# A change to a kernel

A Trainium2 kernel in raw Bass. Each change is traced through the code before it is run; then its result is given, and at the end why.

## The inputs

From the reference program:

~~~python
kernel_name = 'mk_xattn_ffn_d2_seqx_r2_65d3b3'
~~~

The reference program's inputs, by name, type and shape:

~~~text
x: float32 [16, 100, 512]
ctx_1024: float32 [16, 722, 512]
mask_BxS2_bf0: bool [16, 722]
mask_BxS2_bk1: bool [16, 722]
L0_xattn_wq: float32 [512, 512]
L0_xattn_wk: float32 [512, 512]
L0_xattn_wv: float32 [512, 512]
L0_xattn_wo: float32 [512, 512]
L0_xattn_bo: float32 [512]
L0_ffn_norm_w: float32 [512]
L0_ffn_gate_w: float32 [8, 512]
L0_ffn_gate_b: float32 [8]
L0_ffn_mlp1_w: float32 [8, 1024, 512]
L0_ffn_mlp1_b: float32 [8, 1024]
L0_ffn_mlp2_w: float32 [8, 512, 512]
L0_ffn_mlp2_b: float32 [8, 512]
L1_xattn_U_w: float32 [512, 512]
L1_xattn_D_param: float32 [1, 512]
L1_ffn_wg: float32 [512, 8]
L1_ffn_W1: float32 [8, 512, 2048]
L1_ffn_b1: float32 [8, 2048]
L1_ffn_W2: float32 [8, 2048, 512]
L1_ffn_b2: float32 [8, 512]
~~~

## The kernel

This version passes the check below. Parts that the changes do not touch are left out, as marked.

~~~python
from contextlib import ExitStack
import numpy as np
# ... lines 3 to 8 stand in the diff
ACT = mybir.ActivationFunctionType
AX = mybir.AxisListType
P = 128
BATCH, Q, D = 16, 100, 512
KEYS = 722
KH = KEYS // 2
KTILES = -(-KEYS // P)
KLAST = KEYS - (KTILES - 1) * P
DC = D // P
HEADS, HD = 16, 32
HPC = P // HD
TOKENS = BATCH * Q
GROUPS = 4
GT = TOKENS // GROUPS
BPG = BATCH // GROUPS
E = 8
INNER0 = 512
F1 = 2048
BLK = 256
TOP0 = 2
BLOCKS0 = E + (TOP0 * TOKENS - E) // BLK
SLOTS0 = BLOCKS0 * BLK
COUNTS0 = -(-TOKENS // BLK)
CAP1 = int(TOKENS / E * 1.25) + 1
SLOTS1 = E * BLK
LN_EPS = 1e-5
RMS_EPS = float(np.finfo(np.float32).eps)
SCALE = HD ** -0.5
LIMIT, ALPHA = 7.0, 1.702
LOWEST = -3.0e38
FLOOR = -1.0e38
NW = -(-INNER0 // P)
class Chain:
    def __init__(self, eng, sem):
        self.eng, self.sem, self.value = eng, sem, 0
    def __call__(self, ins):
        self.value += 1
        ins.then_inc(self.sem, 1)
        self.eng.wait_ge(self.sem, self.value)
# ... lines 48 to 60 stand in the diff
    with Scope(nc, "const") as s:
        loaded = s.sem("loaded")
        zeroed = s.sem("zeroed")
        pool_made = s.sem("pool_made")
        with nc.Block() as block:
            @block.sync
            def _(sp):
                sp.dma_start(k.x[:, :, :], io["x"]).then_inc(loaded, 16)
                sp.dma_start(k.scale_row[:, :], io["d_param"]).then_inc(loaded, 16)
                sp.wait_ge(loaded, 32)
            @block.gpsimd
            def _(pool):
                step = Chain(pool, pool_made)
                step(pool.memset(k.ident[:, :], 1.0))
                step(pool.affine_select(out=k.ident[:, :], in_=k.ident[:, :], compare_op=ALU.is_equal, fill=0.0,
# ... lines 76 to 85 left out
            def _(dve):
                dve.wait_ge(pool_made, 6)
                dve.tensor_copy(k.ramp[:, :], k.ramp_i[:, :]).then_inc(zeroed, 1)
                dve.wait_ge(zeroed, 1)
def layer_norm_stats(dve, step, x, tmp, stats_done):
    with dve.Fori(0, BATCH) as b:
        dve.bn_stats(tmp.stats[:, bass.ds(b, 1), :].rearrange("p a s -> p (a s)"),
                     x[:, bass.ds(b, 1), :].rearrange("p a d -> p (a d)")).then_inc(stats_done, 1)
# ... lines 94 to 96 left out
    step(dve.tensor_tensor(tmp.mean[:, :], even_mean, odd_mean, ALU.add))
    step(dve.tensor_scalar(tmp.mean[:, :], tmp.mean[:, :], 0.5, None, ALU.mult))
    step(dve.tensor_tensor(tmp.a[:, :], even_mean, odd_mean, ALU.subtract))
    step(dve.tensor_tensor(tmp.a[:, :], tmp.a[:, :], tmp.a[:, :], ALU.mult))
    step(dve.tensor_tensor(tmp.var[:, :], even_m2, odd_m2, ALU.add))
    step(dve.tensor_scalar(tmp.var[:, :], tmp.var[:, :], 1.0 / D, None, ALU.mult))
    step(dve.scalar_tensor_tensor(tmp.var[:, :], tmp.a[:, :], 0.25, tmp.var[:, :], ALU.mult, ALU.add))
def inverse_root(dve, step, act_ready, act_done, act_count, root, value, inv, tmp):
    dve.nop().then_inc(act_ready, 1)
    dve.wait_ge(act_done, act_count)
    step(dve.reciprocal(inv[:, :], root[:, :]))
    step(dve.tensor_tensor(tmp[:, :], inv[:, :], inv[:, :], ALU.mult))
# ... lines 109 to 122 left out
def norm_and_project(nc, io, k, name, weight, out_t, finish):
    with Scope(nc, name) as s:
        n = NormBuffers(s)
        w = s.sb("w", [P, DC, D])
        rows = s.sb("rows", [Q, 2, D])
        rows_t = s.sb("rows_t", [P, DC, TOKENS])
        turned = s.ps("turned", [P, 2, D])
        acc = s.ps("acc", [P, DC, D])
        w_loaded, stats_done, own = s.sem("w_loaded"), s.sem("stats_done"), s.sem("own")
        root_ask, root_done = s.sem("root_ask"), s.sem("root_done")
        norm_done, turn_done = s.sem("norm_done"), s.sem("turn_done")
        turned_free = s.sem("turned_free")
        proj_done, acc_free = s.sem("proj_done"), s.sem("acc_free")
        with nc.Block() as block:
            @block.sync
            def _(sp):
                sp.dma_start(w[:, :, :], io[weight]).then_inc(w_loaded, 16)
            @block.vector
            def _(dve):
# ... lines 142 to 145 left out
                with dve.Fori(0, BATCH // 2) as i:
                    for half in range(2):
                        b = 2 * i + half
                        dve.wait_ge(turn_done, b + 1)
                        dve.tensor_scalar(rows[:, half, :], row(k.x, b), n.mean[:, bass.ds(b, 1)],
                                          n.inv[:, bass.ds(b, 1)], ALU.subtract, ALU.mult).then_inc(norm_done, 1)
# ... lines 152 to 170 left out
            def _(pe):
                pe.sem_inc(turn_done, 2)
                with pe.Fori(0, BATCH // 2) as i:
                    for half in range(2):
# ... lines 175 to 177 left out
                        for c in range(DC):
                            mm = pe.transpose(turned[:, half, c * Q:(c + 1) * Q],
# ... lines 180 to 182 left out
                with pe.Fori(0, GROUPS) as g:
                    pe.wait_ge(turned_free, 2 + BPG + g * BPG)
                    for m in range(DC):
                        pe.wait_ge(acc_free, g * DC + (m + 1))
                        for c in range(DC):
                            mm = pe.matmul(acc[:, m, 0:GT], w[:, c, m * P:(m + 1) * P],
# ... lines 189 to 192 left out
def first_attention(nc, io, k, q_t):
# ... lines 194 to 197 left out
    with Scope(nc, "xattn0") as s:
# ... lines 199 to 213 left out
        turned = s.ps("turned", [P, 2, D])
# ... lines 215 to 221 left out
        turn_done, probs_t_ready, values_done = s.sem("turn_done"), s.sem("probs_t_ready"), s.sem("values_done")
# ... lines 223 to 227 left out
        with nc.Block() as block:
            @block.sync
            def _(sp):
                def load(b, half):
                    sp.dma_start(ctx_t[:, half, :, :], io["ctx_t"][bass.ds(b, 1)].rearrange("a p c n -> p (a c) n"))\
                      .then_inc(ctx_loaded[half], 16)
# ... lines 234 to 252 left out
            def _(pool):
                def place_heads(b, half):
                    for j in range(HPC):
                        rows32 = slice(HD * j, HD * (j + 1))
                        dst = q_head[rows32, half, :, :].rearrange("p (m j) q -> p j m q", j=HPC)[:, j, :, :]
# ... lines 258 to 282 left out
            def _(pe):
                def make_chunk(c, before, half):
                    pe.wait_ge(proj_out, before + 1)
                    if c < K_CHUNKS:
                        m, side = divmod(c, 2)
# ... lines 288 to 303 left out
                def turn(g, h):
                    pe.wait_ge(probs_ready, g + 1)
                    pe.wait_ge(probs_t_ready, g + 1)
                    for t in range(KTILES):
                        n = P if t < KTILES - 1 else KLAST
                        mm = pe.transpose(turned[0:n, t // 3, t % 3 * Q:(t % 3 + 1) * Q],
                                          probs[:, h % 2, t * P:t * P + n], k.ident[0:Q, 0:Q])
                    mm.then_inc(turn_done, 1)
# ... lines 312 to 415 left out
                def copy_turned(g, h):
                    dve.wait_ge(turn_done, g + 3)
                    dve.wait_ge(values_done, g + 1)
                    dve.tensor_copy(probs_t[:, h % 2, :, :].rearrange("p (s t) q -> p s (t q)", s=2),
                                    turned[:, :, 0:3 * Q]).then_inc(probs_t_ready, 1)
# ... lines 421 to 450 left out
        rows = s.sb("rows", [Q, 2, D])
        h = s.sb("h", [Q, 2, D]) if rms else rows
        weight = s.sb("weight", [Q, D])
        rows_t = s.sb("rows_t", [P, 2, DC, Q])
        turned = s.ps("turned", [P, 2, D])
        acc = s.ps("acc", [P, 2, D])
        w_loaded, stats_done, own = s.sem("w_loaded"), s.sem("stats_done"), s.sem("own")
        root_ask, root_done = s.sem("root_ask"), s.sem("root_done")
        norm_done, h_done, turn_done = s.sem("norm_done"), s.sem("h_done"), s.sem("turn_done")
# ... lines 460 to 464 left out
            def _(sp):
                sp.dma_start(w[:, :, :], io[gate]).then_inc(w_loaded, 16)
                sp.dma_start(weight[:, :], io["norm_w"].partition_broadcast(Q)).then_inc(w_loaded, 16)
# ... lines 468 to 534 left out
                def turn(b, half):
                    pe.wait_ge(h_done if rms else norm_done, b + 1)
                    pe.wait_ge(turned_out, b + 1)
                    for c in range(DC):
                        mm = pe.transpose(turned[:, half, c * Q:(c + 1) * Q], h[:, half, c * P:(c + 1) * P],
                                          k.ident[0:Q, 0:Q])
                    mm.then_inc(turn_done, 1)
# ... lines 542 to 561 left out
        self.block_expert = s.sb("block_expert", [1, BLOCKS0], I32)
# ... lines 563 to 569 left out
        left = s.sb("left", [Q, BATCH, E])
        same = s.sb("same", [Q, BATCH, E])
        peak = [s.sb(f"peak{i}", [Q, BATCH]) for i in range(2)]
        first = s.sb("first", [Q, BATCH])
# ... lines 574 to 577 left out
        blocks = s.sb("blocks", [Q, E])
# ... lines 579 to 588 left out
        loaded, own, ask_exp, exp_done = s.sem("loaded"), s.sem("own"), s.sem("ask_exp"), s.sem("exp_done")
# ... lines 590 to 592 left out
            def _(sp):
                if bias is not None:
                    sp.dma_start(gate_bias[:, :], io[bias].partition_broadcast(Q)).then_inc(loaded, 16)
            @block.gpsimd
            def _(pool):
                pool.iota(token_i[:, :], [[Q, BATCH]], base=0, channel_multiplier=1).then_inc(token_made, 1)
            @block.tensor
            def _(pe):
                pe.wait_ge(hot_ready, 1)
                flat = both[:, :, :].rearrange("p b e -> p (b e)")
                before = earlier[:, 0:BATCH, :].rearrange("p b e -> p (b e)")
                pe.matmul(rank[0:Q, 0:BATCH * E], k.before[0:Q, 0:Q], flat, start=True, stop=False)
                pe.matmul(rank[0:Q, 0:BATCH * E], k.ones[0:Q, 0:Q], before, start=False, stop=True)
                pe.matmul(totals[0:Q, 0:E], k.ones[0:Q, 0:Q], earlier[:, BATCH, :],
                          start=True, stop=True).then_inc(ranked, 1)
            @block.scalar
            def _(act):
                act.wait_ge(ask_exp, 1)
                if top == 2:
                    act.activation(a[:, :], b_[:, :], ACT.Exp).then_inc(exp_done, 1)
                else:
                    act.activation(t[:, :, :], left[:, :, :], ACT.Exp).then_inc(exp_done, 1)
# ... lines 615 to 707 left out
            def _(pool):
                for b in range(BATCH):
                    for i in range(top):
                        pool.indirect_dma_start(slots, bass.IndirectOffsetOnAxis(ap=r.send[i][:, b:b + 1], axis=0),
                                                h_all[:, b, :], None).then_inc(sent, 16)
                pool.wait_ge(sent, 16 * BATCH * top)
def gather_outputs(nc, io, k, r, name, top, outputs, out_bias, out):
    with Scope(nc, name) as s:
        bias = s.sb("bias", [E, D])
        got = s.sb("got", [Q, 2, top, D])
        share_t = s.sb("share_t", [E, 2, Q])
        turned = s.ps("turned", [P, 2, D])
        biased = s.ps("biased", [P, 2, D])
        loaded, fetched = s.sem("loaded"), s.sems("fetched", 2)
        turn_done, share_ready, bias_done = s.sem("turn_done"), s.sem("share_ready"), s.sem("bias_done")
        added, own, stored = s.sem("added"), s.sem("own"), s.sem("stored")
        with nc.Block() as block:
            @block.sync
            def _(sp):
                sp.dma_start(bias[:, :], io[out_bias]).then_inc(loaded, 16)
                if out is not None:
                    for b in range(BATCH):
                        sp.wait_ge(added, 2 + b + 1)
                        sp.dma_start(out[b], k.x[:, b, :]).then_inc(stored, 16)
                    sp.wait_ge(stored, 16 * BATCH)
            @block.gpsimd
            def _(pool):
                for b in range(BATCH):
                    pool.wait_ge(added, b + 1)
                    for i in range(top):
                        pool.indirect_dma_start(got[:, b % 2, i, :], None, outputs,
                                                bass.IndirectOffsetOnAxis(ap=r.slot[i][:, b:b + 1], axis=0))\
                            .then_inc(fetched[b % 2], 16)
            @block.tensor
            def _(pe):
                pe.wait_ge(loaded, 16)
                for b in range(BATCH):
                    pe.wait_ge(share_ready, b + 1)
                    pe.transpose(turned[0:E, b % 2, 0:Q], r.share[:, b, :], k.ident[0:Q, 0:Q]).then_inc(turn_done, 1)
                    pe.wait_ge(share_ready, b + 3)
                    pe.wait_ge(added, b + 1)
                    pe.matmul(biased[0:Q, b % 2, :], share_t[:, b % 2, :], bias[:, :],
                              start=True, stop=True).then_inc(bias_done, 1)
            @block.scalar
            def _(act):
                act.sem_inc(share_ready, 2)
                for b in range(BATCH):
                    act.wait_ge(turn_done, b + 1)
                    if b >= 2:
                        act.wait_ge(bias_done, b - 1)
                    act.activation(share_t[:, b % 2, :], turned[0:E, b % 2, 0:Q], ACT.Copy).then_inc(share_ready, 1)
            @block.vector
            def _(dve):
                step = Chain(dve, own)
                dve.sem_inc(added, 2)
                for b in range(BATCH):
# ... lines 764 to 766 left out
                    for i in range(top):
                        ins = dve.scalar_tensor_tensor(k.x[:, b, :], got[:, b % 2, i, :], r.weight[i][:, b:b + 1],
# ... lines 769 to 774 left out
def second_attention(nc, io, k, up_t):
    CHUNKS = 2 * DC
    OWN = 4
    with Scope(nc, "xattn1") as s:
# ... lines 779 to 794 left out
        turned = s.ps("turned", [P, 2, D])
# ... lines 796 to 798 left out
        own, exp_done, turn_done, probs_t_ready = s.sem("own"), s.sem("exp_done"), s.sem("turn_done"), s.sem("probs_t_ready")
        up_ready = s.sem("up_ready")
        mixed_done, x_added, prepared = s.sem("mixed_done"), s.sem("x_added"), s.sem("prepared")
        with nc.Block() as block:
            @block.sync
            def _(sp):
# ... lines 805 to 807 left out
                def load(b, half):
                    rows = io["ctx"][bass.ds(b, 1)].rearrange("a n d -> (a n) d")
                    sp.dma_start(ctx[:, half, 0:KTILES - 1, :],
                                 rows[0:KEYS - KLAST, :].rearrange("(t p) d -> p t d", p=P)).then_inc(ctx_loaded[half], 16)
                    sp.dma_start(ctx[0:KLAST, half, KTILES - 1, :], rows[KEYS - KLAST:KEYS, :])\
                      .then_inc(ctx_loaded[half], 16)
# ... lines 814 to 828 left out
            def _(pe):
                def make_uq(c, b, half):
                    m, side = divmod(c, 2)
                    pe.wait_ge(uq_out, CHUNKS * b + (c + 1))
                    for d in range(DC):
                        mm = pe.matmul(hid[:, c % 2, 0:KH], wu[:, d, m * P:(m + 1) * P],
                                       ctx_t[:, half, d, side * KH:(side + 1) * KH], start=(d == 0), stop=(d == DC - 1))
                    mm.then_inc(uq_done, 1)
                def make_scores(b, half):
                    pe.wait_ge(uq_out, CHUNKS * b + (CHUNKS + 2))
                    pe.wait_ge(peak_ready, b + 1)
                    for side in range(2):
                        for d in range(DC):
                            mm = pe.matmul(scores[0:Q, side, 0:KH], up_now[:, half, d, :],
                                           uq_t[:, half, d, side * KH:(side + 1) * KH], start=(d == 0), stop=(d == DC - 1))
                    mm.then_inc(scores_done, 1)
                def turn(b, half):
                    pe.wait_ge(exp_done, b + 2)
                    pe.wait_ge(probs_t_ready, b + 1)
                    for t in range(KTILES):
                        n = P if t < KTILES - 1 else KLAST
                        mm = pe.transpose(turned[0:n, t // 3, t % 3 * Q:(t % 3 + 1) * Q],
                                          probs[:, half, t * P:t * P + n], k.ident[0:Q, 0:Q])
                    mm.then_inc(turn_done, 1)
                def mix(b, half):
# ... lines 854 to 856 left out
                    for t in range(KTILES):
                        n = P if t < KTILES - 1 else KLAST
                        mm = pe.matmul(mixed[0:Q, half, :], probs_t[0:n, half, t, :], ctx[0:n, half, t, :],
# ... lines 860 to 874 left out
                pe.sem_inc(mixed_done, 2)
                pe.sem_inc(turn_done, 2)
# ... lines 877 to 889 left out
            def _(pool):
                def bring(b, half):
                    pool.tensor_copy(up_now[:, half, :, :], up_t[:, :, bass.ds(b * Q, Q)]).then_inc(up_ready, 1)
                bring(0, 0)
                bring(1, 1)
                with pool.Fori(0, BATCH // 2 - 1) as i:
                    for half in range(2):
                        b = 2 * i + half
                        pool.wait_ge(scores_done, b + 1)
                        bring(b + 2, half)
            @block.scalar
            def _(act):
                def take_uq(c, b, half):
                    m, side = divmod(c, 2)
# ... lines 904 to 906 left out
                def exponentials(b, half):
                    act.wait_ge(own, OWN * b + 3)
                    act.wait_ge(turn_done, b + 1)
                    act.activation(probs[:, half, :], masked[:, :], ACT.Exp, bias=neg_peak[:, half:half + 1],
                                   accum_out=total[:, half:half + 1]).then_inc(exp_done, 1)
                act.sem_inc(uq_out, 2)
# ... lines 913 to 920 left out
                with act.Fori(0, BATCH // 2 - 1) as i:
# ... lines 922 to 925 left out
            def _(dve):
                def softmax_start(b, half):
                    one = slice(half, half + 1)
                    dve.tensor_scalar(hide[:, half, :], row(masks, b), LOWEST, None, ALU.mult).then_inc(own, 1)
                    dve.wait_ge(scores_done, b + 1)
                    dve.wait_ge(own, OWN * b + 1)
                    dve.wait_ge(exp_done, b + 1)
                    dve.tensor_tensor(masked[:, :].rearrange("p (s n) -> p s n", s=2), scores[0:Q, :, 0:KH],
                                      hide[:, half, :].rearrange("p (s n) -> p s n", s=2), ALU.add).then_inc(own, 1)
                    dve.wait_ge(own, OWN * b + 2)
                    dve.tensor_reduce(peak[:, one], masked[:, :], AX.X, ALU.max).then_inc(peak_ready, 1)
                    dve.wait_ge(peak_ready, b + 2)
                    dve.tensor_scalar(neg_peak[:, one], peak[:, one], FLOOR, -1.0, ALU.max, ALU.mult).then_inc(own, 1)
                def batch(b, half, more):
                    dve.wait_ge(turn_done, b + 3)
                    dve.wait_ge(mixed_done, b + 1)
                    dve.tensor_copy(probs_t[:, half, :, :].rearrange("p (s t) q -> p s (t q)", s=2),
                                    turned[:, :, 0:3 * Q]).then_inc(probs_t_ready, 1)
                    dve.reciprocal(inv_total[:, half:half + 1], total[:, half:half + 1]).then_inc(own, 1)
                    dve.wait_ge(own, OWN * b + OWN)
                    dve.wait_ge(mixed_done, b + 3)
                    dve.scalar_tensor_tensor(row(k.x, b), mixed[0:Q, half, :], inv_total[:, half:half + 1], row(k.x, b),
                                             ALU.mult, ALU.add).then_inc(x_added, 1)
                    if more:
                        softmax_start(b + 1, 1 - half)
                dve.sem_inc(peak_ready, 1)
                dve.sem_inc(exp_done, 1)
                dve.sem_inc(probs_t_ready, 1)
                dve.sem_inc(x_added, 2)
                dve.memset(turned[:, :, :], 0.0).then_inc(prepared, 1)
                dve.wait_ge(prepared, 1)
                dve.wait_ge(w_loaded, 32)
                softmax_start(0, 0)
                with dve.Fori(0, BATCH // 2 - 1) as i:
                    for half in range(2):
                        batch(2 * i + half, half, True)
# ... lines 962 to 1149 stand in the diff
    with ExitStack() as whole:
        def sb(name, shape, dt=F32):
            return whole.enter_context(nc.sbuf_tensor(name, shape, dt))
        k = Keep()
        k.x = sb("x", [Q, BATCH, D])
        k.ident = sb("ident", [P, P])
        k.ones = sb("ones", [P, P])
        k.before = sb("before", [P, P])
# ... lines 1158 to 1162 left out
        with nc.sbuf_tensor("q_t", [P, DC, TOKENS], F32) as q_t:
            norm_and_project(nc, io, k, "queries", "wq", q_t,
                             lambda dve, out, acc, m: dve.tensor_scalar(out, acc, SCALE, None, ALU.mult))
            first_attention(nc, io, k, q_t)
        if stop > 1:
            with Scope(nc, "ffn0") as s:
                r = Routing(s, TOP0)
                with Scope(nc, "ffn0h") as sh:
                    h_all = sh.sb("h_all", [Q, BATCH, D])
# ... lines 1172 to 1178 stand in the diff
                norm_and_project(nc, io, k, "up", "u", up_t,
                                 lambda dve, out, acc, m: dve.tensor_scalar(out, acc, 0.0, k.scale_row[:, m:m + 1],
                                                                            ALU.max, ALU.mult))
                second_attention(nc, io, k, up_t)
        if stop > 3:
            with Scope(nc, "ffn1") as s:
                r = Routing(s, 1)
                with Scope(nc, "ffn1h") as sh:
                    h_all = sh.sb("h_all", [Q, BATCH, D])
# ... lines 1188 to 1194 stand in the diff
                d = s.sem("d")
                with nc.Block() as block:
                    @block.sync
                    def _(sp):
                        for b in range(BATCH):
                            sp.dma_start(io["out"][b], k.x[:, b, :]).then_inc(d, 16)
                        sp.wait_ge(d, 16 * BATCH)
# ... lines 1202 to 1207 stand in the diff
        "ctx": a["ctx_1024"],
        "ctx_t": a["ctx_1024"].transpose(0, 2, 1).reshape(BATCH, DC, P, KEYS).transpose(0, 2, 1, 3),
        "mask": a["mask_BxS2_bk1"].reshape(BATCH * KEYS),
# ... lines 1211 to 1225 stand in the diff
    import concourse.bacc as bacc
    from concourse.bass_utils import run_bass_kernel_spmd as run
    arrays = {f"in_{n}": np.ascontiguousarray(v) for n, v in lay_out({n: np.asarray(v) for n, v in inputs.items()}).items()}
    nc = bacc.Bacc("TRN2", target_bir_lowering=False, num_devices=1)
    io = {n[3:]: nc.dram_tensor(n, v.shape, mybir.dt.from_np(v.dtype), kind="ExternalInput").ap() for n, v in arrays.items()}
    io["slots0"] = nc.dram_tensor("slots0", [SLOTS0, D], F32, kind="Internal").ap()
    io["results0"] = nc.dram_tensor("results0", [SLOTS0, D], F32, kind="Internal").ap()
    io["slots1"] = nc.dram_tensor("slots1", [SLOTS1 + TOKENS, D], F32, kind="Internal").ap()
    io["results1"] = nc.dram_tensor("results1", [SLOTS1, D], F32, kind="Internal").ap()
    io["out"] = nc.dram_tensor("out", [BATCH, Q, D], F32, kind="ExternalOutput").ap()
    build(nc, io)
    got = run(nc, [arrays], core_ids=[0])
    return got.results[0]["out"]
~~~

## The check

Each version is built for the chip and then run in the instruction-level simulator with its race detector on. The run must end, and the outputs must be finite and agree with the reference within bounds. A version can fail by a data race, a semaphore race, a deadlock, NaN or inf, wrong values, a read of memory that it has not written, or a refusal by the build. The simulator fills memory that was never written with NaN and refuses most reads of bytes that still belong to an earlier tile. The race detector takes semaphore waits and drains, with what follows from them, as order. Queue order serves between TensorE's matmuls and transposes, except in the row-tile case below; on another engine it does not order a compute instruction's write after an earlier compute instruction's read, whatever the distance. It also counts as data races, when nothing orders them, two engines on one PSUM bank and 32-partition quadrant, reads included; two matmuls from different row tiles of one tiling mode into one bank and quadrant; and two Pool instructions in which different Q7 cores both read or both write the same 16 partitions, the cores being counted from each operand's start partition. A wait on an engine's compute instruction covers its earlier compute instructions. Most reads of SBUF or PSUM bytes last written under another tensor's name are refused, padding included.

## Change 1, to the kernel above

~~~diff
--- before.py
+++ after.py
@@ -3,6 +3,7 @@
 import concourse.bass as bass
 from concourse import mybir
 F32 = mybir.dt.float32
+F32R = mybir.dt.float32r
 I32 = mybir.dt.int32
 U8 = mybir.dt.uint8
 ALU = mybir.AluOpType
@@ -48,13 +49,15 @@
 class Scope(ExitStack):
     def __init__(self, nc, name):
         super().__init__()
-        self.nc, self.stage = nc, name
+        self.nc, self.stage, self.signals = nc, name, []
+        self.callback(lambda: nc.clear_and_free_semaphores(self.signals) if self.signals else None)
     def sb(self, name, shape, dt=F32):
         return self.enter_context(self.nc.sbuf_tensor(f"{self.stage}_{name}", shape, dt))
     def ps(self, name, shape, dt=F32):
         return self.enter_context(self.nc.psum_tensor(f"{self.stage}_{name}", shape, dt))
     def sem(self, name):
-        return self.enter_context(self.nc.semaphore(f"{self.stage}_{name}"))
+        self.signals.append(self.nc.alloc_semaphore(f"{self.stage}_{name}"))
+        return self.signals[-1]
     def sems(self, name, n):
         return [self.sem(f"{name}{i}") for i in range(n)]
 def load_constants(nc, io, k):
@@ -962,188 +965,235 @@
                 batch(BATCH - 2, 0, True)
                 batch(BATCH - 1, 1, False)
                 dve.wait_ge(x_added, 2 + BATCH)
-def experts(nc, io, k, name, blocks, chunks, block_expert, hidden_step):
-    gated = block_expert is not None
+def times(pe, out, left, right, first, last):
+    (lh, ll), (rh, rl) = left, right
+    pe.matmul(out, lh, rh, start=first, stop=False)
+    pe.matmul(out, lh, rl, start=False, stop=False)
+    return pe.matmul(out, ll, rh, start=False, stop=last)
+def high(act, dst, src, func=ACT.Copy):
+    return act.activation(dst, src, func)
+def low(eng, dst, src, upper):
+    return eng.tensor_tensor(dst, src, upper.bitcast(F32), ALU.subtract)
+def experts(nc, io, ident, name, blocks, gated, block_expert):
     PAIRS = NW if gated else F1 // P // 2
     TILES = PAIRS if gated else 2 * PAIRS
-    W2_SLOTS = 2 if gated else 1
+    OUTS = TILES // 2
+    CH = PAIRS + OUTS
+    RING = CH if CH <= 8 else 8
+    assert CH % RING == 0
+    LAPS = CH // RING
+    POOLS = (1, 4) if gated else (0, 3, 6)
+    W = 2 * D
     with Scope(nc, name) as s:
-        w1 = s.sb("w1", [P, 2, DC, 2 * PAIRS * P])
-        w2 = s.sb("w2", [P, W2_SLOTS, TILES, D])
-        b1 = s.sb("b1", [P, 2, 2 * PAIRS])
-        rows = s.sb("rows", [P, 2, 2, D])
-        rows_t = s.sb("rows_t", [P, 2, DC, BLK])
-        hidden_act = s.sb("hidden_act", [P, 2, TILES, BLK])
-        y = s.sb("y", [P, 2, 2, D])
+        raw = s.sb("raw", [P, RING, W])
+        upper = s.sb("upper", [P, RING, W], F32R)
+        lower = s.sb("lower", [P, RING, W], F32R)
+        b1 = s.sb("b1", [P, blocks, 2 * PAIRS])
+        rows = s.sb("rows", [P, 2, D])
+        rows_h, rows_l = (s.sb(n, [P, DC, BLK], F32R) for n in ("rows_h", "rows_l"))
+        act_h, act_l = (s.sb(n, [P, TILES, BLK], F32R) for n in ("act_h", "act_l"))
+        act_f = s.sb("act_f", [P, 2, 2 * BLK])
+        y = s.sb("y", [P, 2, D])
         if gated:
             glu, lin, sig = (s.sb(n, [P, 2, BLK]) for n in ("glu", "lin", "sig"))
         hidden = s.ps("hidden", [P, 4, 2, BLK])
         turned = s.ps("turned", [P, DC, BLK])
         out = s.ps("out", [P, 2, D])
-        rows_loaded, w1_loaded, w2_loaded = s.sems("rows_loaded", 2), s.sems("w1_loaded", 2), s.sems("w2_loaded", 2)
-        turn_done, rows_t_ready, hidden_done = s.sem("turn_done"), s.sem("rows_t_ready"), s.sem("hidden_done")
-        hidden_free, act_ready, out_done = s.sem("hidden_free"), s.sem("act_ready"), s.sem("out_done")
-        y_ready, stored = s.sem("y_ready"), s.sems("stored", 2)
-        glu_ready, sig_ready, own = s.sem("glu_ready"), s.sem("sig_ready"), s.sem("own")
-        slots, results, W1, W2, B1 = (io[n + name[-1]] for n in ("slots", "results", "w1_", "w2_", "b1_"))
+        b1_loaded, rows_loaded, raw_loaded = s.sem("b1_loaded"), s.sem("rows_loaded"), s.sems("raw_loaded", RING)
+        upper_ready, lower_ready = s.sems("upper_ready", RING), s.sems("lower_ready", RING)
+        chunk_done, turn_done = s.sem("chunk_done"), s.sem("turn_done")
+        rows_h_ready, rows_l_ready = s.sem("rows_h_ready"), s.sem("rows_l_ready")
+        hidden_free, act_made, act_h_ready, act_ready = (
+            s.sem("hidden_free"), s.sem("act_made"), s.sem("act_h_ready"), s.sem("act_ready"))
+        y_ready, stored, glu_ready, sig_ready, own = (
+            s.sem("y_ready"), s.sem("stored"), s.sem("glu_ready"), s.sem("sig_ready"), s.sem("own"))
+        slots, results, weights, biases = (io[n + name[-1]] for n in ("slots", "results", "chunks", "b1_"))
+        def used(j, c):
+            return j * LAPS + (c // RING + 1)
+        def ahead(j, c):
+            return (j, c + RING) if c + RING < CH else (j + 1, c + RING - CH)
+        def each_ahead(j, last, do):
+            for c in range(CH):
+                nj, nc_ = ahead(j, c)
+                if not (last and nj is not j):
+                    do(nj, nc_)
         with nc.Block() as block:
             @block.sync
             def _(sp):
-                def load(j, half, first):
-                    if not first:
-                        sp.wait_ge(turn_done, j - 1)
-                    sp.dma_start(rows[:, half, :, :], slots[bass.ds(j * BLK, BLK), :].rearrange("(t p) d -> p t d", p=P))\
-                      .then_inc(rows_loaded[half], 16)
+                def load(j):
+                    sp.wait_ge(turn_done, j + 1)
+                    sp.dma_start(rows[:, :, :], slots[bass.ds(j * BLK, BLK), :].rearrange("(t p) d -> p t d", p=P))\
+                      .then_inc(rows_loaded, 16)
                     e = j
                     if gated:
                         e = sp.value_load(block_expert[0:1, bass.ds(j, 1)], min_val=0, max_val=E - 1)
-                    if not first:
-                        sp.wait_ge(hidden_done, (j - 1) * PAIRS)
-                    sp.dma_start(w1[:, half, :, :], W1[bass.ds(e, 1)].rearrange("a p c f -> p (a c) f"))\
-                      .then_inc(w1_loaded[half], 16)
-                    if not first:
-                        sp.wait_ge(hidden_free, (j - 1) * PAIRS + 4)
-                    sp.dma_start(b1[:, half, :], B1[bass.ds(e, 1)].rearrange("a p f -> p (a f)"))\
-                      .then_inc(w1_loaded[half], 16)
-                    if gated:
-                        load_w2(e, j, half, first)
-                    elif not (first and half == 0):
-                        load_w2(j - 1, j - 1, 1 - half, first)
-                def load_w2(e, j, half, first):
-                    if not first:
-                        sp.wait_ge(out_done, 2 * (j - 1) if gated else 2 * j)
-                    sp.dma_start(w2[:, half % W2_SLOTS, :, :], W2[bass.ds(e, 1)].rearrange("a p c d -> p (a c) d"))\
-                      .then_inc(w2_loaded[half], 16)
-                load(0, 0, True)
-                load(1, 1, True)
-                with sp.Fori(1, blocks // 2) as i:
-                    for half in range(2):
-                        load(2 * i + half, half, False)
-                if not gated:
-                    load_w2(blocks - 1, blocks - 1, 1, False)
+                    for c in range(CH):
+                        sp.wait_ge(lower_ready[c % RING], used(j, c))
+                        sp.dma_start(raw[:, c % RING, :], weights[bass.ds(e, 1), c].rearrange("a p w -> p (a w)"))\
+                          .then_inc(raw_loaded[c % RING], 16)
+                if gated:
+                    with sp.Fori(0, blocks) as j:
+                        e = sp.value_load(block_expert[0:1, bass.ds(j, 1)], min_val=0, max_val=E - 1)
+                        sp.dma_start(b1[:, bass.ds(j, 1), :].rearrange("p a f -> p (a f)"),
+                                     biases[bass.ds(e, 1)].rearrange("a p f -> p (a f)")).then_inc(b1_loaded, 16)
+                else:
+                    sp.dma_start(b1[:, :, :], biases.rearrange("e p f -> p e f")).then_inc(b1_loaded, 16 * blocks)
+                with sp.Fori(0, blocks) as j:
+                    load(j)
             @block.tensor
             def _(pe):
-                def uses(j, half):
-                    return (j - half) * 8 + 16
-                def make_hidden(j, half):
-                    pe.wait_ge(rows_t_ready, j + 2)
-                    pe.wait_ge(w1_loaded[half], 2 * uses(j, half))
+                def turn(j):
+                    pe.wait_ge(rows_loaded, 16 * j + 16)
+                    pe.wait_ge(rows_l_ready, j + 1)
+                    for t in range(2):
+                        for d in range(DC):
+                            mm = pe.transpose(turned[:, d, t * P:(t + 1) * P], rows[:, t, d * P:(d + 1) * P],
+                                              ident[:, :])
+                    mm.then_inc(turn_done, 1)
+                def block_of(j, last):
+                    pe.wait_ge(rows_l_ready, j + 2)
                     for c in range(PAIRS):
+                        w_h, w_l = (w[:, c % RING, :].rearrange("p (s d f) -> p s d f", s=2, d=DC) for w in (upper, lower))
+                        pe.wait_ge(lower_ready[c % RING], used(j, c) + 1)
                         pe.wait_ge(hidden_free, j * PAIRS + (c + 1))
                         for side in range(2):
-                            f = (side * PAIRS + c if gated else 2 * c + side) * P
                             for d in range(DC):
-                                mm = pe.matmul(hidden[:, c % 4, side, :], w1[:, half, d, f:f + P], rows_t[:, half, d, :],
-                                               start=(d == 0), stop=(d == DC - 1))
-                        mm.then_inc(hidden_done, 1)
-                def turn(j, half):
-                    pe.wait_ge(rows_loaded[half], uses(j, half))
-                    pe.wait_ge(rows_t_ready, j + 1)
-                    for t in range(2):
-                        for d in range(DC):
-                            mm = pe.transpose(turned[:, d, t * P:(t + 1) * P], rows[:, half, t, d * P:(d + 1) * P],
-                                              k.ident[:, :])
-                    mm.then_inc(turn_done, 1)
-                def make_out(j, half):
-                    pe.wait_ge(act_ready, j * TILES + TILES)
-                    pe.wait_ge(w2_loaded[half], uses(j, half))
-                    for t in range(2):
-                        pe.wait_ge(y_ready, 2 * j + (t + 1))
-                        for c in range(TILES):
-                            mm = pe.matmul(out[:, t, :], hidden_act[:, half, c, t * P:(t + 1) * P],
-                                           w2[:, half % W2_SLOTS, c, :], start=(c == 0), stop=(c == TILES - 1))
-                        mm.then_inc(out_done, 1)
-                turn(0, 0)
-                make_hidden(0, 0)
-                turn(1, 1)
-                with pe.Fori(0, blocks // 2 - 1) as i:
-                    for half in (1, 0):
-                        j = 2 * i + (2 - half)
-                        make_hidden(j, half)
-                        turn(j + 1, 1 - half)
-                        make_out(j - 1, 1 - half)
-                make_hidden(blocks - 1, 1)
-                make_out(blocks - 2, 0)
-                make_out(blocks - 1, 1)
+                                mm = times(pe, hidden[:, c % 4, side, :], (w_h[:, side, d, :], w_l[:, side, d, :]),
+                                           (rows_h[:, d, :], rows_l[:, d, :]), d == 0, d == DC - 1)
+                        mm.then_inc(chunk_done, 1)
+                    if not last:
+                        turn(j + 1)
+                    pe.wait_ge(y_ready, 2 * j + 2)
+                    for o in range(OUTS):
+                        c = PAIRS + o
+                        w_h, w_l = (w[:, c % RING, :].rearrange("p (s d) -> p s d", s=2) for w in (upper, lower))
+                        pe.wait_ge(lower_ready[c % RING], used(j, c) + 1)
+                        pe.wait_ge(act_ready, j * PAIRS + (2 * o + 2 if gated else o + 3))
+                        for t in range(2):
+                            for side in range(2):
+                                f, cols = 2 * o + side, slice(t * P, (t + 1) * P)
+                                mm = times(pe, out[:, t, :], (act_h[:, f, cols], act_l[:, f, cols]),
+                                           (w_h[:, side, :], w_l[:, side, :]), f == 0, f == TILES - 1)
+                        mm.then_inc(chunk_done, 1)
+                pe.sem_inc(chunk_done, RING)
+                pe.sem_inc(turn_done, 1)
+                turn(0)
+                with pe.Fori(0, blocks - 1) as j:
+                    block_of(j, False)
+                block_of(blocks - 1, True)
+            def make_lower(eng, j, c):
+                eng.wait_ge(upper_ready[c % RING], used(j, c))
+                low(eng, lower[:, c % RING, :], raw[:, c % RING, :], upper[:, c % RING, :])\
+                    .then_inc(lower_ready[c % RING], 1)
+            @block.gpsimd
+            def _(pool):
+                def mine(j, c):
+                    if c % RING in POOLS:
+                        make_lower(pool, j, c)
+                for c in POOLS:
+                    pool.sem_inc(lower_ready[c], 1)
+                for c in range(RING):
+                    mine(0, c)
+                with pool.Fori(0, blocks - 1) as j:
+                    each_ahead(j, False, mine)
+                each_ahead(blocks - 1, True, mine)
             @block.scalar
             def _(act):
-                def copy_turned(j, half):
-                    act.wait_ge(turn_done, j + 1)
-                    act.activation(rows_t[:, half, :, :], turned[:, :, :], ACT.Copy).then_inc(rows_t_ready, 1)
-                def hidden_part(j, half):
-                    for c in range(PAIRS):
-                        n = j * PAIRS + c
-                        if gated:
+                def make_upper(j, c):
+                    act.wait_ge(raw_loaded[c % RING], 16 * used(j, c))
+                    act.wait_ge(chunk_done, j * CH + (c + 1))
+                    high(act, upper[:, c % RING, :], raw[:, c % RING, :]).then_inc(upper_ready[c % RING], 1)
+                def copy_turned(j):
+                    act.wait_ge(turn_done, j + 2)
+                    high(act, rows_h[:, :, :], turned[:, :, :]).then_inc(rows_h_ready, 1)
+                def block_of(j, last):
+                    for c in range(CH):
+                        if c < PAIRS and gated:
                             act.wait_ge(glu_ready, j * PAIRS + (c + 1))
                             act.activation(sig[:, c % 2, :], glu[:, c % 2, :], ACT.Sigmoid, scale=ALPHA).then_inc(sig_ready, 1)
-                        else:
-                            if c == 0:
-                                act.wait_ge(w1_loaded[half], 2 * ((j - half) * 8 + 16))
-                            act.wait_ge(hidden_done, j * PAIRS + (c + 1))
+                        elif c < PAIRS:
+                            act.wait_ge(chunk_done, j * CH + (c + 1 + RING))
+                            act.wait_ge(act_ready, j * PAIRS + (c + 1))
                             for side in range(2):
                                 f = 2 * c + side
-                                ins = act.activation(hidden_act[:, half, f, :], hidden[:, c % 4, side, :], ACT.Gelu,
-                                                     bias=b1[:, half, f:f + 1]).then_inc(act_ready, 1)
-                            act.wait_ge(act_ready, j * TILES + (2 * c + 2))
-                            act.sem_inc(hidden_free, 1)
-                def take_out(j, half, first):
-                    if not first:
-                        act.wait_ge(stored[half], (j - half) * 8)
+                                act.activation(act_f[:, c % 2, side * BLK:(side + 1) * BLK], hidden[:, c % 4, side, :],
+                                               ACT.Gelu, bias=b1[:, bass.ds(j, 1), f]).then_inc(act_made, 1)
+                        nj, nc_ = ahead(j, c)
+                        if not (last and nj is not j):
+                            make_upper(nj, nc_)
+                        if c == PAIRS - 1 and not last:
+                            copy_turned(j + 1)
+                    act.wait_ge(stored, 16 * j + 16)
+                    act.wait_ge(chunk_done, j * CH + (CH + RING))
                     for t in range(2):
-                        act.wait_ge(out_done, 2 * j + (t + 1))
-                        act.activation(y[:, half, t, :], out[:, t, :], ACT.Copy).then_inc(y_ready, 1)
+                        act.activation(y[:, t, :], out[:, t, :], ACT.Copy).then_inc(y_ready, 1)
                     act.wait_ge(y_ready, 2 * j + 4)
-                    act.dma_start(results[bass.ds(j * BLK, BLK), :].rearrange("(t p) d -> p t d", p=P), y[:, half, :, :])\
-                       .then_inc(stored[half], 16)
-                act.sem_inc(rows_t_ready, 1)
+                    act.dma_start(results[bass.ds(j * BLK, BLK), :].rearrange("(t p) d -> p t d", p=P), y[:, :, :])\
+                       .then_inc(stored, 16)
                 act.sem_inc(y_ready, 2)
+                act.sem_inc(stored, 16)
                 if not gated:
-                    act.sem_inc(hidden_free, 4)
-                copy_turned(0, 0)
-                hidden_part(0, 0)
-                copy_turned(1, 1)
-                hidden_part(1, 1)
-                copy_turned(2, 0)
-                take_out(0, 0, True)
-                hidden_part(2, 0)
-                copy_turned(3, 1)
-                take_out(1, 1, True)
-                with act.Fori(1, blocks // 2 - 1) as i:
-                    for half in (1, 0):
-                        j = 2 * i + (2 - half)
-                        hidden_part(j, half)
-                        copy_turned(j + 1, 1 - half)
-                        take_out(j - 1, 1 - half, False)
-                hidden_part(blocks - 1, 1)
-                take_out(blocks - 2, 0, False)
-                take_out(blocks - 1, 1, False)
-                for half in range(2):
-                    act.wait_ge(stored[half], 16 * (blocks // 2))
+                    act.wait_ge(b1_loaded, 16 * blocks)
+                for c in range(RING):
+                    make_upper(0, c)
+                copy_turned(0)
+                with act.Fori(0, blocks - 1) as j:
+                    block_of(j, False)
+                block_of(blocks - 1, True)
+                act.wait_ge(stored, 16 * blocks + 16)
             @block.vector
             def _(dve):
+                def mine(j, c):
+                    if c % RING not in POOLS:
+                        make_lower(dve, j, c)
+                def split_turned(j):
+                    dve.wait_ge(rows_h_ready, j + 1)
+                    low(dve, rows_l[:, :, :], turned[:, :, :], rows_h[:, :, :]).then_inc(rows_l_ready, 1)
+                def block_of(j, last):
+                    for c in range(CH):
+                        one = c % 2
+                        if c < PAIRS and gated:
+                            dve.wait_ge(chunk_done, j * CH + (c + 1 + RING))
+                            dve.tensor_scalar(glu[:, one, :], hidden[:, c % 4, 0, :], b1[:, bass.ds(j, 1), c], LIMIT,
+                                              ALU.add, ALU.min).then_inc(glu_ready, 1)
+                            dve.tensor_scalar(lin[:, one, :], hidden[:, c % 4, 1, :], b1[:, bass.ds(j, 1), PAIRS + c],
+                                              LIMIT, ALU.add, ALU.min).then_inc(hidden_free, 1)
+                            dve.wait_ge(hidden_free, j * PAIRS + (c + 5))
+                            dve.tensor_scalar(lin[:, one, :], lin[:, one, :], -LIMIT, 1.0, ALU.max, ALU.add).then_inc(own, 1)
+                            dve.wait_ge(sig_ready, j * PAIRS + (c + 1))
+                            dve.tensor_tensor(glu[:, one, :], glu[:, one, :], sig[:, one, :], ALU.mult).then_inc(own, 1)
+                            dve.wait_ge(own, 2 * PAIRS * j + (2 * c + 2))
+                            whole, parts = act_f[:, one, 0:BLK], (act_h[:, c, :], act_l[:, c, :])
+                            dve.tensor_tensor(whole, glu[:, one, :], lin[:, one, :], ALU.mult).then_inc(act_made, 1)
+                            dve.wait_ge(act_made, j * PAIRS + (c + 1))
+                        elif c < PAIRS:
+                            whole = act_f[:, one, :]
+                            parts = [a[:, 2 * c:2 * c + 2, :].rearrange("p s n -> p (s n)") for a in (act_h, act_l)]
+                            dve.wait_ge(act_made, j * TILES + (2 * c + 2))
+                            dve.sem_inc(hidden_free, 1)
+                        if c < PAIRS:
+                            dve.tensor_copy(parts[0], whole).then_inc(act_h_ready, 1)
+                            dve.wait_ge(act_h_ready, j * PAIRS + (c + 1))
+                            low(dve, parts[1], whole, parts[0]).then_inc(act_ready, 1)
+                        nj, nc_ = ahead(j, c)
+                        if not (last and nj is not j):
+                            mine(nj, nc_)
+                        if c == PAIRS - 1 and not last:
+                            split_turned(j + 1)
+                for c in range(RING):
+                    if c not in POOLS:
+                        dve.sem_inc(lower_ready[c], 1)
+                dve.sem_inc(rows_l_ready, 1)
+                dve.sem_inc(hidden_free, 4)
                 if not gated:
-                    return
-                def hidden_part(j, half):
-                    dve.wait_ge(w1_loaded[half], 2 * ((j - half) * 8 + 16))
-                    for c in range(PAIRS):
-                        at = j * PAIRS + c
-                        one = c % 2
-                        dve.wait_ge(hidden_done, j * PAIRS + (c + 1))
-                        dve.tensor_scalar(glu[:, one, :], hidden[:, c % 4, 0, :], b1[:, half, c:c + 1], LIMIT,
-                                          ALU.add, ALU.min).then_inc(glu_ready, 1)
-                        dve.tensor_scalar(lin[:, one, :], hidden[:, c % 4, 1, :], b1[:, half, PAIRS + c:PAIRS + c + 1], LIMIT,
-                                          ALU.add, ALU.min).then_inc(hidden_free, 1)
-                        dve.wait_ge(hidden_free, j * PAIRS + (c + 5))
-                        dve.tensor_scalar(lin[:, one, :], lin[:, one, :], -LIMIT, 1.0, ALU.max, ALU.add).then_inc(own, 1)
-                        dve.wait_ge(sig_ready, j * PAIRS + (c + 1))
-                        dve.tensor_tensor(glu[:, one, :], glu[:, one, :], sig[:, one, :], ALU.mult).then_inc(own, 1)
-                        dve.wait_ge(own, 2 * PAIRS * j + (2 * c + 2))
-                        dve.tensor_tensor(hidden_act[:, half, c, :], glu[:, one, :], lin[:, one, :], ALU.mult)\
-                           .then_inc(act_ready, 1)
-                dve.sem_inc(hidden_free, 4)
-                with dve.Fori(0, blocks // 2) as i:
-                    for half in range(2):
-                        hidden_part(2 * i + half, half)
+                    dve.sem_inc(act_ready, 2)
+                dve.wait_ge(b1_loaded, 16 * blocks)
+                for c in range(RING):
+                    mine(0, c)
+                split_turned(0)
+                with dve.Fori(0, blocks - 1) as j:
+                    block_of(j, False)
+                block_of(blocks - 1, True)
 class Keep:
     pass
 def build(nc, io, stop=99):
@@ -1172,7 +1222,7 @@
                     norm_and_route(nc, io, k, "route_norm0", h_all, r.logits, "gate0", True)
                     route(nc, io, k, r, "route0", TOP0, "gate_b")
                     send_rows(nc, r, h_all, io["slots0"], "send0", TOP0)
-                experts(nc, io, k, "experts0", BLOCKS0, NW, r.block_expert, None)
+                experts(nc, io, k.ident, "experts0", BLOCKS0, True, r.block_expert)
                 gather_outputs(nc, io, k, r, "gather0", TOP0, io["results0"], "b2_0", None)
         if stop > 2:
             with nc.sbuf_tensor("up_t", [P, DC, TOKENS], F32) as up_t:
@@ -1188,7 +1238,7 @@
                     norm_and_route(nc, io, k, "route_norm1", h_all, r.logits, "gate1", False)
                     route(nc, io, k, r, "route1", 1, None)
                     send_rows(nc, r, h_all, io["slots1"], "send1", 1)
-                experts(nc, io, k, "experts1", E, None, None, None)
+                experts(nc, io, k.ident, "experts1", E, False, None)
                 gather_outputs(nc, io, k, r, "gather1", 1, io["results1"], "b2_1", io["out"])
         else:
             with Scope(nc, "dump") as s:
@@ -1202,6 +1252,8 @@
 def lay_out(a):
     def turn(w):
         return w.T.reshape(-1, P, w.shape[0]).transpose(1, 0, 2)
+    def chunks(w1, w2):
+        return np.concatenate([w1.reshape(E, -1, P, 2 * D), w2.reshape(E, -1, P, 2 * D)], axis=1)
     w1 = a["L0_ffn_mlp1_w"]
     return {
         "x": a["x"].transpose(1, 0, 2),
@@ -1211,15 +1263,15 @@
         "wq": turn(a["L0_xattn_wq"]), "wk": turn(a["L0_xattn_wk"]), "wv": turn(a["L0_xattn_wv"]),
         "wo": turn(a["L0_xattn_wo"]), "bo": a["L0_xattn_bo"],
         "norm_w": a["L0_ffn_norm_w"], "gate0": turn(a["L0_ffn_gate_w"]), "gate_b": a["L0_ffn_gate_b"],
-        "w1_0": w1.reshape(E, INNER0, 2, DC, P).transpose(0, 4, 3, 2, 1).reshape(E, P, DC, 2 * INNER0),
+        "chunks0": chunks(w1.reshape(E, NW, P, 2, DC, P).transpose(0, 1, 5, 3, 4, 2),
+                          a["L0_ffn_mlp2_w"].reshape(E, D, NW // 2, 2, P).transpose(0, 2, 4, 3, 1)),
         "b1_0": a["L0_ffn_mlp1_b"].reshape(E, NW, P, 2).transpose(0, 2, 3, 1).reshape(E, P, 2 * NW),
-        "w2_0": a["L0_ffn_mlp2_w"].reshape(E, D, NW, P).transpose(0, 3, 2, 1),
         "b2_0": a["L0_ffn_mlp2_b"],
         "u": turn(a["L1_xattn_U_w"]), "d_param": a["L1_xattn_D_param"].reshape(DC, P).T,
         "gate1": a["L1_ffn_wg"].reshape(DC, P, E).transpose(1, 0, 2),
-        "w1_1": a["L1_ffn_W1"].reshape(E, DC, P, F1).transpose(0, 2, 1, 3),
+        "chunks1": chunks(a["L1_ffn_W1"].reshape(E, DC, P, F1 // P // 2, 2, P).transpose(0, 3, 2, 4, 1, 5),
+                          a["L1_ffn_W2"].reshape(E, F1 // P // 2, 2, P, D).transpose(0, 1, 3, 2, 4)),
         "b1_1": a["L1_ffn_b1"].reshape(E, F1 // P, P).transpose(0, 2, 1),
-        "w2_1": a["L1_ffn_W2"].reshape(E, F1 // P, P, D).transpose(0, 2, 1, 3),
         "b2_1": a["L1_ffn_b2"],
     }
 def kernel(**inputs):
~~~

### Trace

1. The hunks, in order.
 - `F32R` is added.
 - `Scope.sem` now allocates by `alloc_semaphore`, with one `clear_and_free_semaphores` callback per scope.
 - `experts` is rewritten: a ring of weight chunks (`raw`, `upper`, `lower`), split float32r matmuls through `times`, and work for Pool. PSUM tensors stay `hidden`, `turned`, `out`.
 - Both calls to `experts` change arguments.
 - `lay_out` gains `chunks0`/`chunks1` and drops the four w1/w2 arrays.

2. Sizes. Gated: PAIRS 4, TILES 4, OUTS 2, CH 6, RING 6, LAPS 1, blocks 8 + 3192//256 = 20. Ungated: 8, 16, 8, 16, 8, 2, blocks 8. Ungated SBUF: ring 3·8·4 KiB = 96, `b1` 0.5, `rows` 4, `rows_h`/`rows_l` 8, `act_h`/`act_l` 32, `act_f` 4, `y` 4, so 148.5 KiB. The old one took 64+32+8+8+32+8 = 152, so it shrinks. PSUM is 4+2+2 = 8 banks, all of them. Space closes.

3. Layout. `w1.reshape(E, NW, P, 2, DC, P)...transpose(0, 1, 5, 3, 4, 2)` gives E,c,p,s,d,f, matching `"p (s d f)"`. mlp2 becomes E,o,p,s,D with tile 2o+s, matching `f = 2 * o + side`. W1 becomes E,c,p,s,d,f and W2 becomes E,o,p,s,D. `b1_0` columns s·NW+c match `c` and `PAIRS + c`. Key names match `"chunks" + name[-1]`. Values stay right.

4. Can a raw load overwrite live data? SP waits `lower_ready[c % RING] >= used(j, c)`. Presets are 1, from Pool for POOLS slots and DVE for the rest; the same engine makes all later increments of that slot. Ungated chunk 0 waits 1 (preset), chunk 8 waits 2 (lower of chunk 0 made), block 1 chunk 0 waits 3. The lower step waited `upper_ready`, so ACT's read of raw is done too. One DMA per slot is in flight, so `16 * used` is unambiguous.

5. Upper. `act.wait_ge(chunk_done, j * CH + (c + 1))`, preset RING: for global chunk n the value n+1 means chunk n−RING is consumed. First trips 1..RING pass on the preset; ungated block 7 chunk 15 waits 128, i.e. chunk 119 is consumed. PE had waited `used + 1` on `lower_ready`, so the subtract's reads of `upper` are covered, and DVE/Pool follow `upper_ready` before writing `lower`. Ordered.

6. Rows. `turn(0)` waits `rows_l_ready` 1 (preset); `split_turned(0)` makes 2; `block_of(0)` and `turn(1)` wait 2. `copy_turned(j+1)` waits `turn_done` j+3, signalled by transposes queued after block j's hidden matmuls, so `rows_h` is free; `rows_l` follows `rows_h_ready`. ACT and DVE both read `turned`'s banks: DVE waits `rows_h_ready`, so there is no bank conflict. SP's reload waits `turn_done` j+1, and the turn before it is done.

7. Gated activations.
 - `hidden_free` preset 4: PE waits n+1, so the reader of chunk n−4 is done. DVE's n+5 covers its own `lin` write and the earlier `glu` write.
 - `own` gains 2 per chunk, waited at 8j+2c+2.
 - Is `act_f` rewritten at c+2 over an unfinished read by `low`? The `own` and `act_made` waits at c+1 name later DVE instructions and so cover it. `glu` and `lin` rewrites follow the `act_made` wait of chunk c.
 - ACT's write of `sig` at c follows `glu_ready` c+1, whose DVE instruction is later than the finished multiply of c−2.

8. Ungated activations. ACT waits `act_ready` 8j+c+1 with preset 2: the DVE split of n−2 is done. `act_made` gains 16 per block, waited at 16j+2c+2, and only then is `hidden_free` raised. PE's `o + 3` is preset 2 plus o+1 pairs; gated `2 * o + 2` counts one tile each. Rewriting `act_h` in block j+1 follows a `chunk_done` beyond block j's output matmuls.

9. PSUM groups. Two sides of one `hidden` bank run one after the other; the second start clears bits, as the Trainium skill states for a zero region, only after the first group has finished. `out[:, 0]` and `out[:, 1]` are separate 2 KiB banks, so interleaved groups do not touch. In `times` only the first matmul starts and only the third ends the group.

10. Deadlock in the middle? Gated block j: ACT's `make_upper(j+1, 0)` needs chunk (j,0) and raw (j+1,0); SP needs `turn(j)` and lower (j,0), both from block j−1. At c = 3 ACT waits for `turn(j+1)`, which PE issues after hidden chunk 3 and before `out`, needing no later ACT work. At c = 4 the output chunk needs `act_ready` and `y_ready` 2j+2, from block j−1. Ungated c = 0..7 prepare (j, 8..15); c = 8..15 prepare (j+1, 0..7) after output chunks whose lowers exist. SP's `raw(1, 8)` waits lower (1,0), made at block 0, c = 8, and rows 2 are needed only in block 1. Nothing cycles. In the last block `nj is not j` drops the extra chunks, since `ahead` returns the same object otherwise.

11. Output. `stored` has preset 16; block j waits 16j+16, so j stores are complete; the end waits 336 or 144. `y_ready` 2j+4 precedes the DMA. Closed.

12. `b1`. Gated: 20 DMAs, waited at 320 in full by DVE. Ungated: `then_inc(b1_loaded, 16 * blocks)` is 128 from one DMA. Is that legal? The Trainium skill says the issuing sequencer adds the excess of a larger multiple of 16, and the full count still needs every engine's data. ACT waits 128. `b1[:, bass.ds(j, 1), c]` is [P,1].

13. Operand legality. All float32r matmul operands are written through F32R tensors by ACT, DVE or Pool; Pool touches only `raw`, `upper`, `lower` in SBUF. Both DVE SBUF inputs start at partition 0, and so do all Pool operands, so no two Q7 cores share partitions. Transposes stay fp32 with `ident`.

14. Semaphore clearing. The callback is registered first, so it runs last, after the `nc.Block` has closed. Every DMA's completion is waited by some engine in `experts`. Whether the bulk clear is followed by enough ordering before the next scope reuses numbers is not visible here, and the Trainium skill does not say; no printed line shows a fault.

15. Weighing. No certain fault appears. The riskiest new access is the reuse of a ring slot across ACT, DVE, Pool, PE and SP; `act.wait_ge(chunk_done, j * CH + (c + 1))` and SP's wait on `lower_ready` close it. The remaining doubt is the bulk clear and builder rules on float32r. The version is expected to pass.

Verdict before the run: it passes the check (chance of passing: 77 in 100).

### Result

The version failed with a semaphore race.

~~~text
SemaphoreRace: SP (I-93) increments semaphore 100:queries_w_loaded from 0 to 16 but is not ordered after Pool (I-89), which cleared it: on hardware the increment may land before that and be discarded.
~~~

## Trying a fix

The message sets SP (I-93), which raises `queries_w_loaded` (semaphore 100) from 0 to 16, against Pool's clear (I-89). The increment comes from `sp.dma_start(w[:, :, :], io[weight]).then_inc(w_loaded, 16)`, the first act of SP in the `queries` scope. The clear likely belongs to the `const` scope, closed just before: the change's callback calls `clear_and_free_semaphores(self.signals)`, which clears on Pool and gives the numbers back. The new scope takes number 100 again, and SP waits for nothing before its DMA, so the clear may discard the 16. Step 14 left exactly this ordering open. A repair can hold every engine until Pool has cleared. Every scope uses the same callback, so a barrier there mends all later reuses too; a wait in `norm_and_project` would mend only the hand-overs into its own scopes.

~~~diff
--- before.py
+++ after.py
@@ -51,5 +51,9 @@
         super().__init__()
         self.nc, self.stage, self.signals = nc, name, []
-        self.callback(lambda: nc.clear_and_free_semaphores(self.signals) if self.signals else None)
+        self.callback(self.retire)
+    def retire(self):
+        if self.signals:
+            self.nc.clear_and_free_semaphores(self.signals)
+            self.nc.all_engine_barrier()
     def sb(self, name, shape, dt=F32):
         return self.enter_context(self.nc.sbuf_tensor(f"{self.stage}_{name}", shape, dt))
~~~

The barrier follows the clear in Pool's program, so SP and the other engines reach the next scope's increments only after it. One barrier per scope with semaphores keeps the bulk clear and touches no count or buffer. The new risk is the barrier call itself, which no printed line uses. The first fault also stopped the run before `experts`, so its float32r splits, its ring and the 128 increment on one DMA remain untested; the trace's counts for them hold on recounting. Chance of passing: 75 in 100.

The patched version passed the check.

The pass confirms that order after the clear was what was missing, and that the float32r splits, the ring and the increment of 128 pass too; nothing ran on a chip. The patch cures the fault and keeps the bulk clear. It rules out any overlap across the end of a scope that has semaphores, the last included, where no further scope follows.

## Why change 1 failed

The rule that decides the case is that an increment that is to count after a clear of its semaphore must be ordered after that clear. It comes from the message; the check only lists a semaphore race among the failures. The Trainium skill's overview supports it: engines have their own instruction streams and synchronize only through semaphores.

Before the change each semaphore was entered as its own `self.nc.semaphore(...)` context. That version passed, but what its exit does is not printed.

A chip could be harmed, by the message: the increment may be discarded, which would leave a wait on `w_loaded` short, likely a hang (not run).

The trace in hindsight. Step 14 reached the place and dropped it. It said the ordering after the bulk clear "is not visible here" and that "no printed line shows a fault". The absence is printed: the callback consists of the one call, and no wait or barrier follows it in `Scope`. What the call does inside is not printed, so the step could leave that open, but the expected pass then rested on the call itself ordering the other engines, with nothing printed to support it.

Beyond the callback running last, the only order it checked was that the DMAs inside `experts` are waited for. That bears on what comes before the clear. The hazard lies after it, and the `Scope` change reaches each stage built on that class, the first hand-over from "const" to "queries" included.

That the callback runs last, after the block has closed, is correct, but a closed block orders nothing behind a later Pool instruction. Step 15 then named the weight ring as the riskiest place and left the clear as a residual doubt. The sizes and counts of steps 2, 5, 8 and 11 recount correctly.

To carry over. When a change moves semaphore clearing into its own call and frees the numbers for reuse, check what orders the first increment of the next owner, on every engine, after the clear; waits before the clear do not do it.
